# A change to a kernel

A Trainium2 kernel in raw Bass. Each change is traced through the code before it is run; then its result is given, and at the end why.

## The inputs

From the reference program:

~~~python
kernel_name = 'mk_gnn_preln_d1_gnn_r64_ae5e61'
~~~

The reference program's inputs, by name, type and shape:

~~~text
x: float32 [50000, 256]
src: int32 [75000]
dst: int32 [75000]
L0_gnn_Wq: float32 [256, 256]
L0_gnn_Wk: float32 [256, 256]
L0_gnn_Wv: float32 [256, 256]
L0_gnn_Wo_w: float32 [256, 256]
L0_gnn_Wo_b: float32 [256]
L0_gnn_ln1_g: float32 [256]
L0_gnn_ln1_b: float32 [256]
L0_gnn_ln2_g: float32 [256]
L0_gnn_ln2_b: float32 [256]
L0_gnn_ffn_w1: float32 [256, 512]
L0_gnn_ffn_b1: float32 [512]
L0_gnn_ffn_w2: float32 [512, 256]
L0_gnn_ffn_b2: float32 [256]
~~~

## The kernel

This version passes the check below. Parts that the changes do not touch are left out, as marked.

~~~python
from contextlib import ExitStack
import concourse.bass as bass
from concourse import mybir
P = 128
FEAT = 256
HEADS = 8
HEAD = FEAT // HEADS
HID = 512
KH = FEAT // P
HM = HID // P
GT = 4
SGT = 8
SGN = SGT * P
QS = FEAT + HEADS
# ... lines 15 to 29 left out
def program(nc, x, src, dst, Wq, Wk, Wv, Wo, Wo_b, g1, b1, g2, b2, W1, fb1, W2, fb2, out):
    N = x.shape[0]
    E = src.shape[0]
    SG = -(-N // SGN)
    T = SG * SGT
    T0 = T - SGT
    LAP = SG * SGN - N
    NB = -(-T // P)
    NT = NB * P
    W = E // P + 4
    assert T + SGT <= NT and N < 65535 and N >= SGN and T0 * P < 32768 * 4
    qs_d = nc.dram_tensor("qs_table", [N, QS], fp32).ap()
    kv_d = nc.dram_tensor("kv_table", [N, 2 * FEAT], fp32).ap()
# ... lines 43 to 46 left out
    with outer:
        keep = lambda n, s, d=fp32: outer.enter_context(nc.sbuf_tensor(n, s, d))
        ident = keep("ident", [P, P])
        colf = keep("colf", [P, P])
        idx_src = keep("idx_src", [P, NT], u32)
        idx_dst = keep("idx_dst", [P, NT], u32)
        slot_dst = keep("slot_dst", [P, NT])
        tile_row = keep("tile_row", [P, NT])
        sself = keep("sself", [P, T, HEADS])
        rstd_all = keep("rstd_all", [P, T])
        nbias_all = keep("nbias_all", [P, T])
# ... lines 58 to 64 stand in the diff
        b1col = keep("b1col", [P, KH])
        with ExitStack() as early:
            wqkv = [early.enter_context(nc.sbuf_tensor(f"wqkv{k}", [P, KH, 3 * FEAT], fp32r)) for k in range(2)]
# ... lines 68 to 71 left out
def tensors(nc, stack):
    return (lambda n, s, d=fp32: stack.enter_context(nc.sbuf_tensor(n, s, d)),
            lambda n, s, d=fp32: stack.enter_context(nc.psum_tensor(n, s, d)),
            lambda n: stack.enter_context(nc.semaphore(n)))
def prepare(nc, env):
    (x, src, dst, ident, colf, idx_src, idx_dst, slot_dst, flag, vec, hb1, b1col, ep_src, ep_dst) = (
        env[k] for k in "x src dst ident colf idx_src idx_dst slot_dst flag vec hb1 b1col ep_src ep_dst".split())
    N, E, T, T0, LAP, NB, NT, W = (env[k] for k in "N E T T0 LAP NB NT W".split())
    PADS = (W + 1) * P - E
# ... lines 81 to 87 stand in the diff
        padd = sb("padd", [1, PADS], i32)
        pads = sb("pads", [1, PADS], i32)
        coli = sb("coli", [P, P], i32)
# ... lines 91 to 93 left out
        rowf = env["tile_row"]
# ... lines 95 to 106 left out
        first = sb("first", [P, 1])
# ... lines 108 to 121 left out
        vb = sb("vb", [P, NB, WIN])
        mi = sb("mi", [P, NB, WIN], i32)
        vi = sb("vi", [P, NB, WIN], i32)
# ... lines 125 to 131 stand in the diff
        consts = sem("constants_made")
        wiped = sem("windows_wiped")
        padded = sem("edges_padded")
        edges = sem("edges_loaded")
        own = sem("dve_own")
        cmp_ready = sem("compare_ready")
        coarse_ready = sem("coarse_ready")
# ... lines 139 to 157 left out
            sp.dma_start(dn[:, :], ep_dst[1:W * P + 1].rearrange("(p c) -> p c", p=P)).then_inc(edges, 16)
            sp.dma_start(se[:, :], ep_src[0:W * P].rearrange("(p c) -> p c", p=P)).then_inc(edges, 16)
        @block.scalar
# ... lines 161 to 171 stand in the diff
            nc.gpsimd.memset(pads[:, :], PAD_SRC).then_inc(consts, 1)
            nc.gpsimd.memset(ident[:, :], 0.0)
            nc.gpsimd.memset(ones[:, :], 1.0)
# ... lines 175 to 179 left out
            nc.gpsimd.affine_select(out=ident[:, :], in_=ident[:, :], compare_op=ALU.not_equal, fill=1.0,
# ... lines 181 to 202 left out
        def _(pe):
            pe.wait_ge(cmp_ready, 1)
            pe.wait_ge(consts, 2)
            for h in range(2):
                for k in range(NB):
# ... lines 208 to 213 stand in the diff
            pe.wait_ge(consts, 3)
            for q, buf in enumerate((va, vb)):
                for k in range(NB):
                    tr = nc.tensor.transpose(pt[q][:, k * P:(k + 1) * P], buf[:, k, 0:P], ident[:, :])
            tr.then_inc(slots_turned, 1)
        @block.vector
        def _(v):
            done = [0]
            def seq(ins):
                done[0] += 1
                ins.then_inc(own, 1)
                v.wait_ge(own, done[0])
            v.wait_ge(consts, 2)
            seq(nc.vector.tensor_copy(colf[:, :], coli[:, :]))
# ... lines 228 to 237 left out
            seq(nc.vector.tensor_copy(first[:, :], de[:, 0:1]))
            seq(nc.vector.tensor_scalar(cmpm[:, 0, :], rowf[:, :], first[:, 0:1], None, ALU.is_gt))
            seq(nc.vector.tensor_scalar(rowl[:, :], rowf[:, :], float(P), None, ALU.add))
            nc.vector.tensor_scalar(cmpm[:, 1, :], rowl[:, :], first[:, 0:1], None, ALU.is_gt).then_inc(cmp_ready, 1)
# ... lines 242 to 248 left out
            seq(nc.vector.tensor_scalar(coarse[:, :], pc[:, 0:2 * NB], -1.0, 0.0, ALU.add, ALU.max))
# ... lines 250 to 264 left out
            seq(nc.vector.tensor_tensor(cnt[:, 0:NB], start[:, 1, :], start[:, 0, :], ALU.subtract))
# ... lines 266 to 268 left out
            seq(nc.vector.tensor_scalar(tot[:, 0:1], pc[0:1, 64:65], float(P * W), None, ALU.is_equal))
            seq(nc.vector.tensor_scalar(tot[:, 1:2], pc[0:1, 65:66], float(N), None, ALU.is_equal))
            seq(nc.vector.tensor_scalar(tot[:, 2:3], pc[0:1, 66:67], 0.0, None, ALU.is_equal))
# ... lines 272 to 280 stand in the diff
            v.wait_ge(win_loaded, 16 * 6 * NB)
            seq(nc.vector.tensor_tensor(dl[:, :, :], wdst[:, :, :], bp[:, 0, :].unsqueeze(2).broadcast_to([P, NB, WIN]), ALU.subtract))
# ... lines 283 to 292 left out
            seq(nc.vector.tensor_tensor(vb[:, :, :], dl[:, :, :], off[:, :].unsqueeze(2).broadcast_to([P, NB, WIN]), ALU.add))
# ... lines 294 to 313 left out
            nc.vector.tensor_copy(idx_src[:, :], pt[0][:, 0:NT])
            seq(nc.vector.tensor_copy(slot_dst[:, :], pt[1][:, 0:NT]))
# ... lines 316 to 318 left out
def inverse_deviation(nc, v, own, base, stat, tmp, tmpi, rstd, nbias):
# ... lines 320 to 322 left out
    nc.vector.tensor_tensor(diff, mean_e, mean_o, ALU.subtract).then_inc(own, 1)
# ... lines 324 to 343 left out
def project(nc, env):
    x, qs_d, kv_d, ident, sself, rstd_all, nbias_all, wqkv = (
        env[k] for k in "x qs_d kv_d ident sself rstd_all nbias_all wqkv".split())
    N, SG = env["N"], env["SG"]
    with ExitStack() as stack:
        sb, ps, sem = tensors(nc, stack)
# ... lines 350 to 360 left out
        tp = [ps(f"tp{k}", [P, 512]) for k in range(KH)]
# ... lines 362 to 369 left out
        h_ready = sem("h_ready")
# ... lines 371 to 380 left out
        def rows(i, b):
            first = (N - SGN) if isinstance(i, int) and i == SG - 1 else i * SGN
            return bass.ds(first + b * GT * P, GT * P)
        def every(eng, body):
            body(0)
            with eng.Fori(1, SG - 1) as i:
                body(i)
            body(SG - 1)
        @block.sync
        def _(sp):
            def load(i, b):
                if not (isinstance(i, int) and i == 0):
                    sp.wait_ge(h_ready, 2 * i + b - 1)
                sp.dma_start(xg[b][:, :, :], x[rows(i, b), :].rearrange("(j p) c -> p j c", p=P)).then_inc(x_loaded[b], 16)
            def store(i, b):
                sp.wait_ge(score_ready, 2 * i + b + 1)
                sp.dma_start(qs_d[rows(i, b), :].rearrange("(j p) c -> p j c", p=P), qs[b][:, :, :]).then_inc(qs_stored[b], 16)
                sp.wait_ge(kv_ready, GT * (2 * i + b + 1))
                sp.dma_start(kv_d[rows(i, b), :].rearrange("(j p) c -> p j c", p=P), kv[b][:, :, :]).then_inc(kv_stored[b], 16)
# ... lines 400 to 424 left out
        def _(v):
            def norm(i, b, t):
# ... lines 427 to 432 left out
                if not (isinstance(i, int) and i == 0):
                    v.wait_ge(h_ready, g - 1)
# ... lines 435 to 437 left out
                nc.vector.tensor_copy(nbias_all[:, bass.ds(t, GT)], nbias[b][:, :]).then_inc(norm_ready, 1)
            def low(i, b):
                g = 2 * i + b
                for k in range(KH):
                    v.wait_ge(hi_ready, KH * g + k + 1)
                    nc.vector.tensor_tensor(ht[b][1][:, k, :], tp[k][:, :], ht[b][0][:, k, :].bitcast(fp32),
                                            ALU.subtract).then_inc(lo_ready, 1)
# ... lines 445 to 455 left out
            def body(i):
                final = isinstance(i, int) and i == SG - 1
                for b in range(2):
                    if not (final and b == 1):
                        low(*((i, 1) if b == 0 else (i + 1, 0)))
                    if not final:
                        norm(i + 1, b, SGT * (i + 1) + GT * b)
                    scores(i, b, SGT * i + GT * b)
# ... lines 464 to 468 left out
        def _(act):
            def make_h(i, b):
                g = 2 * i + b
                act.wait_ge(norm_ready, g + 1)
                if not (isinstance(i, int) and i == 0):
                    act.wait_ge(turned, KH * (g - 1))
# ... lines 475 to 477 left out
                ins.then_inc(h_ready, 1)
            def high(i, b):
# ... lines 480 to 482 left out
                for k in range(KH):
                    act.wait_ge(turned, KH * g + k + 1)
                    nc.scalar.activation(ht[b][0][:, k, :], tp[k][:, :], ACT.Copy).then_inc(hi_ready, 1)
            def stage(i, b):
# ... lines 487 to 490 left out
                for j in range(GT):
                    act.wait_ge(projected, GT * g + j + 1)
                    nc.scalar.activation(kv[b][:, j, :], kvp[j][:, :], ACT.Copy).then_inc(kv_ready, 1)
                    if j % 2:
                        nc.scalar.activation(qs[b][:, j - 1:j + 1, 0:FEAT], qp[j // 2][:, :, :], ACT.Copy).then_inc(q_ready, 1)
            def body(i):
                final = isinstance(i, int) and i == SG - 1
                for b in range(2):
                    if not (final and b == 1):
                        high(*((i, 1) if b == 0 else (i + 1, 0)))
                    if not final:
                        make_h(i + 1, b)
                    stage(i, b)
# ... lines 504 to 508 left out
        def _(pe):
            def turn(i, b):
                g = 2 * i + b
                pe.wait_ge(h_ready, g + 1)
                for k in range(KH):
                    if not (isinstance(i, int) and i == 0 and b == 0):
                        pe.wait_ge(lo_ready, KH * (g - 1) + k + 1)
# ... lines 516 to 518 left out
            def multiply(i, b):
                g = 2 * i + b
                pe.wait_ge(lo_ready, KH * (g + 1))
                for j in range(GT):
# ... lines 523 to 527 left out
                    for k in range(KH):
                        for a, w in ((0, 0), (0, 1), (1, 0)):
                            lhs = ht[b][a][:, k, j * P:(j + 1) * P]
                            nc.tensor.matmul(qp[j // 2][:, j % 2, :], lhs, wqkv[w][:, k, 0:FEAT], start=n == 0, stop=n == 5)
                            mm = nc.tensor.matmul(kvp[j][:, :], lhs, wqkv[w][:, k, FEAT:3 * FEAT], start=n == 0, stop=n == 5)
                            n += 1
                    mm.then_inc(projected, 1)
            def body(i):
                for b in range(2):
                    if isinstance(i, int) and i == 0 and b == 0:
                        turn(0, 0)
                    nxt = (i, 1) if b == 0 else (i + 1, 0)
                    if not (isinstance(i, int) and i == SG - 1 and b == 1):
                        turn(*nxt)
                    multiply(i, b)
            every(pe, body)
def general(nc, env):
    (ident, colf, tile_row, idx_src, idx_dst, slot_dst, sself, flag, qs_d, kv_d, ep_src, ep_dst, agg_d) = (
        env[k] for k in "ident colf tile_row idx_src idx_dst slot_dst sself flag qs_d kv_d ep_src ep_dst agg_d".split())
    N, E, T, T0, LAP = (env[k] for k in "N E T T0 LAP".split())
    C = -(-E // P)
    with ExitStack() as stack:
        sb, ps, sem = tensors(nc, stack)
# ... lines 551 to 597 left out
        def walk(eng, chunk, before=None, after=None):
# ... lines 599 to 608 left out
        def _(sp):
            need = sp.value_load(flag[0:1, 0:1], min_val=0, max_val=1)
            with sp.If(need > 0):
# ... lines 612 to 623 left out
                sp.dma_start(kv_d[:, FEAT:2 * FEAT], agg_d).then_inc(rewritten, 16)
# ... lines 625 to 660 left out
        def _(pe):
            need = pe.value_load(flag[0:1, 0:1], min_val=0, max_val=1)
            with pe.If(need > 0):
                def chunk(s, t, c, second):
# ... lines 665 to 670 left out
                    else:
                        pe.wait_ge(hot_ready, n + 1)
                        nc.tensor.transpose(otp[:, 0:P], ehot[:, :], ident[:, :]).then_inc(hot_turned, 1)
# ... lines 674 to 679 left out
        def _(v):
            need = v.value_load(flag[0:1, 0:1], min_val=0, max_val=1)
            with v.If(need > 0):
                def before(t):
                    v.wait_ge(tile_own, TILE_STEPS * t + 1)
                    nc.vector.tensor_copy(base[:, :], tile_row[:, bass.ds(t, 1)]).then_inc(tile_own, 1)
                def chunk(s, t, c, second):
# ... lines 687 to 690 left out
                    nc.vector.tensor_tensor(rel[:, :], ids[:, 1:2], base[:, :], ALU.subtract).then_inc(own, 1)
# ... lines 692 to 694 left out
                    if not second:
                        nc.vector.tensor_scalar(ehot[:, :], colf[:, :], rel[:, 0:1], None, ALU.is_equal).then_inc(own, 1)
# ... lines 697 to 699 left out
                        nc.vector.tensor_tensor(spread[:, :, :], ehot[:, :].unsqueeze(1).broadcast_to([P, HEADS, P]),
                                                pos[:, :].unsqueeze(2).broadcast_to([P, HEADS, P]), ALU.mult).then_inc(spread_ready, 1)
# ... lines 702 to 708 left out
                    else:
                        nc.vector.tensor_scalar(ehot[:, :], colf[:, :], rel[:, 0:1], None, ALU.is_equal).then_inc(hot_ready, 1)
# ... lines 711 to 714 left out
                        nc.vector.tensor_tensor(score[:, :], score[:, :], mep[:, 0:HEADS], ALU.subtract).then_inc(own, 1)
# ... lines 716 to 718 left out
                        nc.vector.tensor_tensor(wm[:, 0:FEAT].rearrange("p (h d) -> p h d", d=HEAD),
                                                ekv[:, FEAT:2 * FEAT].rearrange("p (h d) -> p h d", d=HEAD),
                                                wm[:, FEAT:QS].unsqueeze(2).broadcast_to([P, HEADS, HEAD]), ALU.mult).then_inc(wm_ready, 1)
# ... lines 722 to 725 left out
                def after(t, row):
# ... lines 727 to 732 left out
                    nc.vector.tensor_tensor(res[:, :].rearrange("p (h d) -> p h d", d=HEAD),
                                            acc[:, 0:FEAT].rearrange("p (h d) -> p h d", d=HEAD),
                                            inv[:, :].unsqueeze(2).broadcast_to([P, HEADS, HEAD]), ALU.mult).then_inc(res_ready, 1)
                    v.wait_ge(res_ready, t + 1)
                    nc.vector.memset(gmax[:, :], 0.0)
                    nc.vector.memset(acc[:, :], 0.0).then_inc(tile_own, 1)
                nc.vector.memset(gmax[:, :], 0.0)
# ... lines 740 to 748 stand in the diff
    with ExitStack() as stack:
        sb, ps, sem = tensors(nc, stack)
        isrc = sb("isrc", [P, SGT], u32)
        idst = sb("idst", [P, SGT], u32)
        qg = sb("qg", [P, SGT, QS])
        kvg = sb("kvg", [P, SGT, 2 * FEAT])
        qk = sb("qk", [P, SGT, FEAT])
        tin = sb("tin", [P, 4, SGT, HEADS])
# ... lines 757 to 767 left out
        pslot = sb("pslot", [P, SGT, HEADS])
        sel = sb("sel", [P, SGT, 2, HEADS])
        hot = sb("hot", [P, SGT, P])
        msg = sb("msg", [P, SGT, FEAT])
        alone = sb("alone", [P, 3, SGT, HEADS])
        pself = sb("pself", [P, SGT, HEADS])
# ... lines 774 to 777 left out
        hres = sb("hres", [P, GT, FEAT])
        agg = sb("agg", [P, GT, FEAT])
        at = [sb(f"at{k}", [P, KH, GT * P], fp32r) for k in range(2)]
        mid = sb("mid", [P, GT, FEAT])
# ... lines 782 to 788 stand in the diff
        tmpi = [sb(f"tmpi_of{k}", [P, GT], i32) for k in range(2)]
        rstd = [sb(f"rstd_of{k}", [P, GT]) for k in range(2)]
        nbias = [sb(f"nbias_of{k}", [P, GT]) for k in range(2)]
        tp = [ps(f"tq{k}", [P, 512]) for k in range(KH)]
        segp = [ps(f"segp{k}", [P, 2, FEAT]) for k in range(2)]
        yp = [ps(f"yp{k}", [P, 2, FEAT]) for k in range(2)]
        hp = ps("hp", [P, 512])
        ap = ps("ap", [P, 512])
        chunk_bank = [hp, tp[0], tp[1], hp]
# ... lines 798 to 812 left out
        msg_ready = sem("messages_ready")
# ... lines 814 to 816 left out
        h_ready = sem("h_again")
# ... lines 818 to 821 left out
        agg_ready = sem("agg_ready")
        agg_turned = sem("agg_turned")
        at_hi = sem("at_high")
        at_lo = sem("at_low")
# ... lines 826 to 840 stand in the diff
        fin_ready = sem("out_ready")
        block = stack.enter_context(nc.Block())
        ATT = 21
        def is_first(i, b=0):
            return isinstance(i, int) and i == 0 and b == 0
        def is_last(i):
            return isinstance(i, int) and i == SG - 1
        def before(i, b):
            return (i, 0, 2 * i) if b else (i - 1, 1, 2 * i - 1)
        def every(eng, body):
            body(0)
            with eng.Fori(1, SG - 1) as i:
                body(i)
            body(SG - 1)
        def rows(i, b):
            first = (N - SGN) if is_last(i) else i * SGN
            return bass.ds(first + b * GT * P, GT * P)
        @block.sync
        def _(sp):
            def load(i, b):
                g = 2 * i + b
                if not (isinstance(i, int) and i == 0):
                    sp.wait_ge(h_ready, g - 1)
                    sp.wait_ge(xb_ready, g - 1)
                sp.dma_start(xg[b][:, :, :], x[rows(i, b), :].rearrange("(j p) c -> p j c", p=P)).then_inc(x_loaded[b], 16)
                if not (isinstance(i, int) and i == 0):
                    sp.wait_ge(agg_ready, 2 * (g - 1))
                sp.dma_start(vrow[b][:, :, :], kv_d[rows(i, b), FEAT:2 * FEAT].rearrange("(j p) c -> p j c", p=P)).then_inc(v_loaded[b], 16)
            def store(i, b):
                sp.wait_ge(fin_ready, 2 * i + b + 1)
                sp.dma_start(out[rows(i, b), :].rearrange("(j p) c -> p j c", p=P), fin[b][:, :, :]).then_inc(stored[b], 16)
            for b in range(2):
# ... lines 873 to 887 stand in the diff
            store(SG - 2, 1)
            for b in range(2):
                sp.wait_ge(stored[b], 16 * SG)
            store(SG - 1, 0)
            store(SG - 1, 1)
            for b in range(2):
                sp.wait_ge(stored[b], 16 * (SG + 1))
# ... lines 895 to 902 stand in the diff
                        bounds_check=top_row, oob_is_err=False).then_inc(gathered, 16)
                    nc.gpsimd.indirect_dma_start(
                        out=kvg[:, t, :], out_offset=None, in_=kv_d,
                        in_offset=bass.IndirectOffsetOnAxis(ap=isrc[:, t:t + 1], axis=0),
                        bounds_check=top_row, oob_is_err=False).then_inc(gathered, 16)
            def weigh_own(i, b):
                pool.wait_ge(v_loaded[b], 16 * (i + 1))
                pool.wait_ge(pself_ready, i + 1)
# ... lines 911 to 961 stand in the diff
                g = 2 * i + b
                act.wait_ge(nrm_ready, g + 1)
                act.wait_ge(x_loaded[b], 16 * (i + 1))
                if not is_first(i, b):
                    act.wait_ge(mid_sum, 2 * g)
                for j in range(GT):
                    ins = nc.scalar.activation(hres[:, j, :], xg[b][:, j, :], ACT.Relu, bias=nrm[b][:, 1, j:j + 1],
                                               scale=nrm[b][:, 0, j:j + 1])
                ins.then_inc(h_ready, 1)
            def gelus(gp, first):
# ... lines 972 to 982 stand in the diff
                    act.wait_ge(agg_turned, KH * g + k + 1)
                    if not is_first(i, b) and k == 0:
                        act.wait_ge(wo_done, 2 * g)
                    nc.scalar.activation(at[0][:, k, :], tp[k][:, :], ACT.Copy).then_inc(at_hi, 1)
# ... lines 987 to 990 left out
            def norm1(i, b):
                act.wait_ge(n1_own, (LN_STEPS + 1) * (2 * i + b + 1))
                for j in range(GT):
                    ins = nc.scalar.activation(mid[:, j, :], mid[:, j, :], ACT.Identity, bias=nbias[0][:, j:j + 1], scale=rstd[0][:, j:j + 1])
                ins.then_inc(z1_ready, 1)
            def mid_high(i, b):
                g = 2 * i + b
                for k in range(KH):
# ... lines 999 to 1005 stand in the diff
                    ins = nc.scalar.activation(fin[bp][:, j, :], fin[bp][:, j, :], ACT.Identity, bias=nbias[1][:, j:j + 1], scale=rstd[1][:, j:j + 1])
                ins.then_inc(z2_ready, 1)
            exps(0)
            h_again(0, 0)
            def body(i):
                for b in range(2):
                    _, bp, gp = before(i, b)
                    if not is_first(i, b):
                        gelus(gp, is_first(i))
                    agg_high(i, b)
                    if b == 1 and not is_last(i):
                        exps(i + 1)
                    norm1(i, b)
                    mid_high(i, b)
                    if not is_first(i, b):
                        norm2(gp, bp)
                    if b == 0:
                        h_again(i, 1)
                    elif not is_last(i):
                        h_again(i + 1, 0)
            every(act, body)
# ... lines 1027 to 1029 left out
        def _(v):
            def stage_norm(i, b):
                g = 2 * i + b
                if not (isinstance(i, int) and i == 0):
                    v.wait_ge(h_ready, g - 1)
                nc.vector.tensor_copy(nrm[b][:, 0, :], rstd_all[:, bass.ds(SGT * i + GT * b, GT)])
                nc.vector.tensor_copy(nrm[b][:, 1, :], nbias_all[:, bass.ds(SGT * i + GT * b, GT)]).then_inc(nrm_ready, 1)
            def att_scores(i):
                v.wait_ge(gathered, 16 * 2 * SGT * (i + 1))
                if not is_first(i):
# ... lines 1040 to 1046 left out
            def att_max(i):
# ... lines 1048 to 1054 left out
                nc.vector.tensor_scalar(alone[:, 0, :, :], sself[:, bass.ds(SGT * i, SGT), :], 0.0, None, ALU.min).then_inc(att_own, 1)
# ... lines 1056 to 1062 left out
                nc.vector.tensor_tensor(less[:, 1, :], own_t[:, :], top[:, :], ALU.subtract).then_inc(less_ready, 1)
# ... lines 1064 to 1084 left out
            def att_messages(i):
# ... lines 1086 to 1093 left out
                for t in range(SGT):
                    nc.vector.tensor_scalar(hot[:, t, :], colf[:, :], tin[:, 2, t, 0:1], None, ALU.is_equal)
                nc.vector.tensor_copy(isrc[:, :], idx_src[:, bass.ds(SGT * i + SGT, SGT)])
                nc.vector.tensor_copy(idst[:, :], idx_dst[:, bass.ds(SGT * i + SGT, SGT)])
                v.wait_ge(att_own, c + 1)
                nc.vector.tensor_tensor(
                    msg[:, :, :].rearrange("p t (h d) -> p t h d", d=HEAD),
                    kvg[:, :, FEAT:2 * FEAT].rearrange("p t (h d) -> p t h d", d=HEAD),
                    pslot[:, :, :].unsqueeze(3).broadcast_to([P, SGT, HEADS, HEAD]), ALU.mult).then_inc(msg_ready, 1)
            def att_own_weights(i):
# ... lines 1104 to 1110 left out
                if not is_first(i):
                    v.wait_ge(vself_ready, 2 * i)
                nc.vector.tensor_tensor(pself[:, :, :], alone[:, 2, :, :], got[:, :, 0, :], ALU.add).then_inc(pself_ready, 1)
            def sum_agg(i, b):
                g = 2 * i + b
                v.wait_ge(vself_ready, g + 1)
                if not is_first(i, b):
                    v.wait_ge(agg_turned, KH * g)
                for k in range(2):
                    v.wait_ge(seg_done, 2 * g + k + 1)
                    nc.vector.tensor_tensor(agg[:, 2 * k:2 * k + 2, :], segp[k][:, :, :], vrow[b][:, 2 * k:2 * k + 2, :], ALU.add).then_inc(agg_ready, 1)
            def agg_low(i, b):
                g = 2 * i + b
                for k in range(KH):
                    v.wait_ge(at_hi, KH * g + k + 1)
                    nc.vector.tensor_tensor(at[1][:, k, :], tp[k][:, :], at[0][:, k, :].bitcast(fp32), ALU.subtract).then_inc(at_lo, 1)
            def sum_mid(i, b):
                g = 2 * i + b
# ... lines 1129 to 1138 stand in the diff
                ins.then_inc(n1_own, 1)
                v.wait_ge(n1_own, (LN_STEPS + 1) * g + 1)
                inverse_deviation(nc, v, n1_own, (LN_STEPS + 1) * g + 1, stat[0], tmp[0], tmpi[0], rstd[0][:, :], nbias[0][:, :])
# ... lines 1142 to 1155 stand in the diff
                for k in range(2):
                    v.wait_ge(ffn_done, 2 * gp + k + 1)
                    nc.vector.tensor_tensor(fin[bp][:, 2 * k:2 * k + 2, :], yp[k][:, :, :], res2[bp][:, 2 * k:2 * k + 2, :], ALU.add).then_inc(fin_sum, 1)
            def finish_group(ip, bp, gp):
                v.wait_ge(fin_sum, 2 * gp + 2)
# ... lines 1161 to 1163 left out
                c = (LN_STEPS + 2) * gp
                v.wait_ge(n2_own, c + 1)
                inverse_deviation(nc, v, n2_own, c + 1, stat[1], tmp[1], tmpi[1], rstd[1][:, :], nbias[1][:, :])
                v.wait_ge(z2_ready, gp + 1)
                nc.vector.tensor_tensor(fin[bp][:, :, :], fin[bp][:, :, :], vec[:, G2, :].unsqueeze(1).broadcast_to([P, GT, FEAT]),
                                        ALU.mult).then_inc(n2_own, 1)
                v.wait_ge(n2_own, c + LN_STEPS + 2)
                v.wait_ge(xb_ready, gp + 1)
                nc.vector.tensor_tensor(fin[bp][:, :, :], fin[bp][:, :, :], xb[bp][:, :, :], ALU.add).then_inc(fin_ready, 1)
# ... lines 1173 to 1175 left out
            nc.vector.tensor_copy(isrc[:, :], idx_src[:, 0:SGT])
            nc.vector.tensor_copy(idst[:, :], idx_dst[:, 0:SGT])
# ... lines 1178 to 1185 left out
            def body(i):
                for b in range(2):
                    ip, bp, gp = before(i, b)
                    if b == 0:
                        stage_norm(i, 1)
                    elif not is_last(i):
                        stage_norm(i + 1, 0)
                    attend = b == 1 and not is_last(i)
                    sum_agg(i, b)
                    agg_low(i, b)
                    if attend:
                        att_max(i + 1)
                    sum_mid(i, b)
                    if attend:
                        att_weights(i + 1)
                    scale_mid(i, b)
                    if attend:
                        att_messages(i + 1)
                    if not is_first(i, b):
                        sum_fin(ip, bp, gp)
                    mid_low(i, b)
                    if not is_first(i, b):
                        finish_group(ip, bp, gp)
                    if b == 0 and not is_last(i):
                        att_scores(i + 1)
                    if attend:
                        att_own_weights(i + 1)
            every(v, body)
# ... lines 1214 to 1216 left out
        def _(pe):
            def product(out_ap, pairs):
                n = 0
                for lhs, rhs in pairs:
                    for a, c in ((0, 0), (0, 1), (1, 0)):
                        mm = nc.tensor.matmul(out_ap, lhs[a], rhs[c], start=n == 0, stop=n == 3 * len(pairs) - 1)
                        n += 1
                return mm
            def turn_scores(i):
                pe.wait_ge(tin_ready, i + 1)
                if not is_first(i):
                    pe.wait_ge(pself_ready, i)
                for k in range(3):
                    tr = nc.tensor.transpose(ap[:, k * P:(k + 1) * P], tin[:, k:k + 2, :, :].rearrange("p k t h -> p (k t h)"), ident[:, :])
                tr.then_inc(tin_turned, 1)
            def turn_weights(i):
                pe.wait_ge(tback_ready, i + 1)
                for k in range(3):
                    tr = nc.tensor.transpose(ap[:, k * SH:k * SH + P], tback[:, k, :], ident[:, :])
                tr.then_inc(tback_turned, 1)
            def select_loops(i):
                pe.wait_ge(msg_ready, i + 1)
                for t in range(SGT):
                    mm = nc.tensor.matmul(ap[:, 256 + 16 * t:272 + 16 * t], hot[:, t, :],
                                          sel[:, t, :, :].rearrange("p s h -> p (s h)"), start=True, stop=True)
                mm.then_inc(sel_turned, 1)
            def segments(i, b):
                g = 2 * i + b
# ... lines 1245 to 1251 stand in the diff
            def turn_agg(i, b):
                g = 2 * i + b
                pe.wait_ge(agg_ready, 2 * g + 2)
                if not is_first(i, b):
                    pe.wait_ge(gelu_done, HM * g - 1)
                for k in range(KH):
                    for j in range(GT):
                        tr = nc.tensor.transpose(tp[k][:, j * P:(j + 1) * P], agg[:, j, k * P:(k + 1) * P], ident[:, :])
                    tr.then_inc(agg_turned, 1)
            def project_out(i, b):
# ... lines 1262 to 1276 stand in the diff
                        tr = nc.tensor.transpose(tp[k][:, j * P:(j + 1) * P], mid[:, j, k * P:(k + 1) * P], ident[:, :])
                    tr.then_inc(mid_turned, 1)
            def hidden(gp, first):
                pe.wait_ge(ot_lo, KH * (gp + 1))
                for m in range(HM):
                    if m == 3:
                        pe.wait_ge(gelu_done, HM * gp + 1)
                    elif m == 0 and not first:
                        pe.wait_ge(gelu_done, HM * gp)
# ... lines 1286 to 1299 stand in the diff
            def body(i):
                for b in range(2):
                    ip, bp, gp = before(i, b)
                    attend = b == 1 and not is_last(i)
# ... lines 1304 to 1326 stand in the diff
    import numpy as np
    import concourse.bacc as bacc
# ... lines 1329 to 1340 left out
~~~

## The check

Each version is built for the chip and then run in the instruction-level simulator with its race detector on. The run must end, and the outputs must be finite and agree with the reference within bounds. A version can fail by a data race, a semaphore race, a deadlock, NaN or inf, wrong values, a read of memory that it has not written, or a refusal by the build. The simulator fills memory that was never written with NaN and refuses most reads of bytes that still belong to an earlier tile.

## Change 1, to the kernel above

~~~diff
--- before.py
+++ after.py
@@ -58,7 +58,7 @@
         flag = keep("flag", [1, 1], i32)
         wo = [keep(f"wo{k}", [P, KH, FEAT], fp32r) for k in range(2)]
         w1 = [keep(f"w1{k}", [P, KH, HID], fp32r) for k in range(2)]
-        w2 = [keep(f"w2{k}", [P, HM, FEAT], fp32r) for k in range(2)]
+        w2 = keep("w2", [P, HM, FEAT])
         vec = keep("vec", [P, 6, FEAT])
         WOB, G1, B1, G2, B2, FB2 = range(6)
         hb1 = keep("hb1", [P, HM])
@@ -81,7 +81,7 @@
     SPLIT = next(d for d in range(16, 0, -1) if E % d == 0)
     weights = [(env["Wq"], env["wqkv"], 0, FEAT), (env["Wk"], env["wqkv"], FEAT, FEAT),
                (env["Wv"], env["wqkv"], 2 * FEAT, FEAT), (env["Wo"], env["wo"], 0, FEAT),
-               (env["W1"], env["w1"], 0, HID), (env["W2"], env["w2"], 0, FEAT)]
+               (env["W1"], env["w1"], 0, HID)]
     with ExitStack() as stack:
         sb, ps, sem = tensors(nc, stack)
         raw = [sb(f"raw{i}", [P, w.shape[0] // P, w.shape[1]]) for i, (w, _, _, _) in enumerate(weights)]
@@ -125,7 +125,10 @@
         vo = sb("vo", [P, NB, WIN], i32)
         hole = sb("hole", [P, NB, WIN], i32)
         tot = sb("tot", [1, 4])
+        g1col = sb("g1col", [P, KH])
+        bias_ready = sem("hidden_bias_ready")
         pc = ps("pc", [P, 512])
+        pb = ps("pb", [P, 512])
         pt = [ps("pt0", [P, 512]), ps("pt1", [P, 512])]
         loaded = sem("weights_loaded")
         vecs = sem("vectors_loaded")
@@ -161,11 +164,13 @@
         def _(act):
             for i, (w, _, _, _) in enumerate(weights):
                 act.dma_start(raw[i][:, :, :], w.rearrange("(k p) n -> p k n", p=P)).then_inc(loaded, 16)
+            act.dma_start(env["w2"][:, :, :], env["W2"].rearrange("(k p) n -> p k n", p=P)).then_inc(loaded, 16)
             for i, v in enumerate([env["Wo_b"], env["g1"], env["b1"], env["g2"], env["b2"], env["fb2"]]):
                 act.dma_start(vec[:, i, :], v.partition_broadcast(P)).then_inc(vecs, 16)
             act.dma_start(hb1[:, :], env["fb1"].rearrange("(m p) -> p m", p=P), allow_slow_non_contiguous=True).then_inc(vecs, 16)
             act.dma_start(b1col[:, :], env["b1"].rearrange("(m p) -> p m", p=P), allow_slow_non_contiguous=True).then_inc(vecs, 16)
-            act.wait_ge(vecs, 16 * 8)
+            act.dma_start(g1col[:, :], env["g1"].rearrange("(m p) -> p m", p=P), allow_slow_non_contiguous=True).then_inc(vecs, 16)
+            act.wait_ge(vecs, 16 * 9)
         @block.gpsimd
         def _(pool):
             nc.gpsimd.memset(padd[:, :], PAD_DST)
@@ -208,6 +213,13 @@
                     c = h * NB + k
                     mm = nc.tensor.matmul(pc[:, c:c + 1], cmpm[:, h, k * P:(k + 1) * P], ones[:, 0:1], start=True, stop=True)
             mm.then_inc(coarse_ready, 1)
+            pe.wait_ge(loaded, 16 * (len(weights) + 1))
+            pe.wait_ge(vecs, 16 * 9)
+            for m in range(HM):
+                for k in range(KH):
+                    mm = nc.tensor.matmul(pb[:, m:m + 1], raw[4][:, k, m * P:(m + 1) * P], b1col[:, k:k + 1],
+                                          start=k == 0, stop=k == KH - 1)
+            mm.then_inc(bias_ready, 1)
             pe.wait_ge(sums_ready, 1)
             nc.tensor.matmul(pc[:, 64:67], ones[:, :], sums[:, :], start=True, stop=True).then_inc(tot_ready, 1)
             pe.wait_ge(slots_ready, 1)
@@ -272,9 +284,13 @@
             seq(nc.vector.tensor_tensor(tot[:, 0:1], tot[:, 0:1], tot[:, 1:2], ALU.mult))
             seq(nc.vector.tensor_tensor(tot[:, 0:1], tot[:, 0:1], tot[:, 2:3], ALU.mult))
             seq(nc.vector.tensor_scalar(flag[:, :], tot[:, 0:1], -1.0, 1.0, ALU.mult, ALU.add))
-            v.wait_ge(vecs, 16 * 8)
+            v.wait_ge(vecs, 16 * 9)
             seq(nc.vector.tensor_tensor(vec[:, 5, :], vec[:, 5, :], vec[:, 2, :], ALU.add))
-            v.wait_ge(loaded, 16 * len(weights))
+            v.wait_ge(loaded, 16 * (len(weights) + 1))
+            v.wait_ge(bias_ready, 1)
+            seq(nc.vector.tensor_tensor(hb1[:, :], hb1[:, :], pb[:, 0:HM], ALU.add))
+            for k in range(KH):
+                seq(nc.vector.tensor_scalar(raw[4][:, k, :], raw[4][:, k, :], g1col[:, k:k + 1], None, ALU.mult))
             for i, (_, parts, c, n) in enumerate(weights):
                 seq(nc.vector.tensor_copy(parts[0][:, :, c:c + n], raw[i][:, :, :]))
                 seq(nc.vector.tensor_tensor(parts[1][:, :, c:c + n], raw[i][:, :, :], parts[0][:, :, c:c + n].bitcast(fp32), ALU.subtract))
@@ -740,9 +756,9 @@
                 nc.vector.memset(acc[:, :], 0.0).then_inc(tile_own, 1)
                 walk(v, chunk, before, after)
 def finish(nc, env):
-    (x, out, qs_d, kv_d, ident, colf, idx_src, idx_dst, slot_dst, sself, rstd_all, nbias_all, wo, w1, w2, vec, hb1, b1col) = (
+    (x, out, qs_d, kv_d, ident, colf, idx_src, idx_dst, slot_dst, sself, rstd_all, nbias_all, wo, w1, w2, vec, hb1) = (
         env[k] for k in ("x out qs_d kv_d ident colf idx_src idx_dst slot_dst sself rstd_all nbias_all "
-                         "wo w1 w2 vec hb1 b1col").split())
+                         "wo w1 w2 vec hb1").split())
     N, SG = env["N"], env["SG"]
     WOB, G1, B1, G2, B2, FB2 = range(6)
     SH = SGT * HEADS
@@ -782,7 +798,6 @@
         ot = [sb(f"ot{k}", [P, KH, GT * P], fp32r) for k in range(2)]
         res2 = [sb(f"res2{b}", [P, GT, FEAT]) for b in range(2)]
         hid = sb("hid", [P, HM, GT * P])
-        hd = [sb(f"hd{k}", [P, HM, GT * P], fp32r) for k in range(2)]
         fin = [sb(f"fin{b}", [P, GT, FEAT]) for b in range(2)]
         stat = [sb(f"stat_of{k}", [P, GT, 6]) for k in range(2)]
         tmp = [sb(f"tmp_of{k}", [P, 5, GT]) for k in range(2)]
@@ -826,15 +841,13 @@
         wo_done = sem("projected_out")
         mid_sum = sem("residual_summed")
         z1_ready = sem("normed1")
-        mid_ready = sem("mid_ready")
+        mid_scaled = sem("mid_scaled")
         mid_turned = sem("mid_turned")
         ot_hi = sem("ot_high")
         ot_lo = sem("ot_low")
         res2_ready = sem("residual2_ready")
         chunk_done = sem("hidden_chunk")
         gelu_done = sem("gelu_done")
-        hd_hi = sem("hidden_high")
-        hd_lo = sem("hidden_low")
         ffn_done = sem("ffn_done")
         fin_sum = sem("residual2_summed")
         z2_ready = sem("normed2")
@@ -873,15 +886,11 @@
                 sp.sem_inc(stored[b], 16)
             load(0, 0)
             load(0, 1)
-            load(1, 0)
-            store(0, 0)
-            with sp.Fori(1, SG - 2) as i:
-                load(i, 1)
-                store(i - 1, 1)
+            with sp.Fori(0, SG - 2) as i:
                 load(i + 1, 0)
                 store(i, 0)
-            load(SG - 2, 1)
-            store(SG - 3, 1)
+                load(i + 1, 1)
+                store(i, 1)
             load(SG - 1, 0)
             store(SG - 2, 0)
             load(SG - 1, 1)
@@ -895,8 +904,8 @@
         @block.gpsimd
         def _(pool):
             top_row = pool.to_reg(N - 1)
-            def gather(i):
-                for t in range(SGT):
+            def gather(i, half):
+                for t in range(GT * half, GT * half + GT):
                     nc.gpsimd.indirect_dma_start(
                         out=qg[:, t, :], out_offset=None, in_=qs_d,
                         in_offset=bass.IndirectOffsetOnAxis(ap=idst[:, t:t + 1], axis=0),
@@ -911,51 +920,48 @@
                 vh = vrow[b][:, :, :].rearrange("p j (h d) -> p (j h) d", d=HEAD)
                 ph = pself[:, GT * b:GT * b + GT, :].rearrange("p j h -> p (j h)").unsqueeze(2).broadcast_to([P, GT * HEADS, HEAD])
                 nc.gpsimd.tensor_tensor(vh, vh, ph, ALU.mult).then_inc(vself_ready, 1)
-            def residuals(i, b):
-                g = 2 * i + b
-                pool.wait_ge(h_ready, g + 1)
+            def first_residual(i, b):
+                pool.wait_ge(h_ready, 2 * i + b + 1)
                 nc.gpsimd.tensor_tensor(hres[:, :, :], hres[:, :, :], vec[:, WOB, :].unsqueeze(1).broadcast_to([P, GT, FEAT]),
                                         ALU.add).then_inc(hres_ready, 1)
+            def last_residual(i, b):
                 pool.wait_ge(x_loaded[b], 16 * (i + 1))
                 if not (isinstance(i, int) and i == 0):
-                    pool.wait_ge(fin_ready, g - 1)
+                    pool.wait_ge(fin_ready, 2 * i + b - 1)
                 nc.gpsimd.tensor_tensor(xb[b][:, :, :], xg[b][:, :, :], vec[:, B2, :].unsqueeze(1).broadcast_to([P, GT, FEAT]),
                                         ALU.add).then_inc(xb_ready, 1)
-            def hidden_low(gp):
-                for m in range(HM):
-                    pool.wait_ge(hd_hi, HM * gp + m + 1)
-                    nc.gpsimd.tensor_tensor(hd[1][:, m, :], hid[:, m, :], hd[0][:, m, :].bitcast(fp32), ALU.subtract).then_inc(hd_lo, 1)
             def second_residual(i, b):
-                g = 2 * i + b
-                pool.wait_ge(mid_ready, g + 1)
-                if not (isinstance(i, int) and i == 0):
-                    pool.wait_ge(fin_sum, 2 * (g - 1))
-                nc.gpsimd.tensor_tensor(res2[b][:, :, :], mid[:, :, :], vec[:, FB2, :].unsqueeze(1).broadcast_to([P, GT, FEAT]),
+                pool.wait_ge(mid_scaled, 2 * i + b + 1)
+                nc.gpsimd.tensor_tensor(res2[b][:, :, :], res2[b][:, :, :], vec[:, FB2, :].unsqueeze(1).broadcast_to([P, GT, FEAT]),
                                         ALU.add).then_inc(res2_ready, 1)
             nc.gpsimd.memset(qg[:, :, :], 0.0)
             nc.gpsimd.memset(kvg[:, :, :], 0.0).then_inc(cleared, 1)
             pool.wait_ge(cleared, 2)
-            gather(0)
+            gather(0, 0)
+            gather(0, 1)
+            pool.wait_ge(msg_ready, 1)
             weigh_own(0, 0)
+            gather(1, 0)
             def body(i):
-                for b in range(2):
-                    if b == 0 and not is_last(i):
-                        pool.wait_ge(msg_ready, i + 1)
-                        residuals(i, b)
-                        gather(i + 1)
-                        if not is_first(i, b):
-                            hidden_low(before(i, b)[2])
-                    else:
-                        if not is_first(i, b):
-                            hidden_low(before(i, b)[2])
-                        residuals(i, b)
-                    second_residual(i, b)
-                    if b == 0:
-                        weigh_own(i, 1)
-                    elif not is_last(i):
-                        weigh_own(i + 1, 0)
-            every(pool, body)
-            hidden_low(2 * SG - 1)
+                first_residual(i, 0)
+                if not is_last(i):
+                    gather(i + 1, 1)
+                last_residual(i, 0)
+                second_residual(i, 0)
+                weigh_own(i, 1)
+                first_residual(i, 1)
+                last_residual(i, 1)
+                second_residual(i, 1)
+                if not is_last(i):
+                    pool.wait_ge(msg_ready, i + 2)
+                    weigh_own(i + 1, 0)
+            body(0)
+            gather(2, 0)
+            with pool.Fori(1, SG - 2) as i:
+                body(i)
+                gather(i + 2, 0)
+            body(SG - 2)
+            body(SG - 1)
         @block.scalar
         def _(act):
             def h_again(i, b):
@@ -972,11 +978,8 @@
                 for m in range(HM):
                     act.wait_ge(chunk_done, HM * gp + m + 1)
                     if not first and m == 0:
-                        act.wait_ge(hd_lo, HM * gp)
                         act.wait_ge(ffn_done, 2 * gp)
                     nc.scalar.activation(hid[:, m, :], chunk_bank[m][:, :], ACT.Gelu, bias=hb1[:, m:m + 1]).then_inc(gelu_done, 1)
-                    act.wait_ge(gelu_done, HM * gp + m + 1)
-                    nc.scalar.activation(hd[0][:, m, :], hid[:, m, :], ACT.Copy).then_inc(hd_hi, 1)
             def agg_high(i, b):
                 g = 2 * i + b
                 for k in range(KH):
@@ -999,7 +1002,7 @@
                     act.wait_ge(mid_turned, KH * g + k + 1)
                     if not is_first(i, b) and k == 0:
                         act.wait_ge(chunk_done, HM * g)
-                    nc.scalar.activation(ot[0][:, k, :], tp[k][:, :], ACT.Identity, bias=b1col[:, k:k + 1]).then_inc(ot_hi, 1)
+                    nc.scalar.activation(ot[0][:, k, :], tp[k][:, :], ACT.Copy).then_inc(ot_hi, 1)
             def norm2(gp, bp):
                 act.wait_ge(n2_own, (LN_STEPS + 2) * gp + LN_STEPS + 1)
                 for j in range(GT):
@@ -1129,10 +1132,10 @@
                 v.wait_ge(hres_ready, g + 1)
                 if not is_first(i, b):
                     v.wait_ge(mid_turned, KH * g)
-                    v.wait_ge(res2_ready, g)
+                    v.wait_ge(mid_scaled, g)
                 for k in range(2):
                     v.wait_ge(wo_done, 2 * g + k + 1)
-                    nc.vector.tensor_tensor(mid[:, 2 * k:2 * k + 2, :], yp[k][:, :, :], hres[:, 2 * k:2 * k + 2, :], ALU.add).then_inc(mid_sum, 1)
+                    nc.vector.tensor_tensor(mid[:, 2 * k:2 * k + 2, :], segp[k][:, :, :], hres[:, 2 * k:2 * k + 2, :], ALU.add).then_inc(mid_sum, 1)
                 v.wait_ge(mid_sum, 2 * g + 2)
                 for j in range(GT):
                     ins = nc.vector.bn_stats(stat[0][:, j, :], mid[:, j, :])
@@ -1142,14 +1145,15 @@
             def scale_mid(i, b):
                 g = 2 * i + b
                 v.wait_ge(z1_ready, g + 1)
-                nc.vector.tensor_tensor(mid[:, :, :], mid[:, :, :], vec[:, G1, :].unsqueeze(1).broadcast_to([P, GT, FEAT]),
-                                        ALU.mult).then_inc(mid_ready, 1)
+                if not (isinstance(i, int) and i == 0):
+                    v.wait_ge(fin_sum, 2 * (g - 1))
+                nc.vector.tensor_tensor(res2[b][:, :, :], mid[:, :, :], vec[:, G1, :].unsqueeze(1).broadcast_to([P, GT, FEAT]),
+                                        ALU.mult).then_inc(mid_scaled, 1)
             def mid_low(i, b):
                 g = 2 * i + b
                 for k in range(KH):
                     v.wait_ge(ot_hi, KH * g + k + 1)
-                    nc.vector.scalar_tensor_tensor(ot[1][:, k, :], tp[k][:, :], b1col[:, k:k + 1], ot[0][:, k, :].bitcast(fp32),
-                                                   ALU.add, ALU.subtract).then_inc(ot_lo, 1)
+                    nc.vector.tensor_tensor(ot[1][:, k, :], tp[k][:, :], ot[0][:, k, :].bitcast(fp32), ALU.subtract).then_inc(ot_lo, 1)
             def sum_fin(ip, bp, gp):
                 v.wait_ge(res2_ready, gp + 1)
                 v.wait_ge(stored[bp], 16 * (ip + 1))
@@ -1245,7 +1249,7 @@
                 pe.wait_ge(msg_ready, i + 1)
                 for j in range(GT):
                     if j % 2 == 0 and not is_first(i, b):
-                        pe.wait_ge(agg_ready, 2 * (g - 1) + j // 2 + 1)
+                        pe.wait_ge(mid_sum, 2 * (g - 1) + j // 2 + 1)
                     mm = nc.tensor.matmul(segp[j // 2][:, j % 2, :], hot[:, GT * b + j, :], msg[:, GT * b + j, :], start=True, stop=True)
                     if j % 2:
                         mm.then_inc(seg_done, 1)
@@ -1262,15 +1266,13 @@
                 g = 2 * i + b
                 pe.wait_ge(at_lo, KH * (g + 1))
                 for j in range(GT):
-                    if j % 2 == 0 and not (is_first(i, b) or (is_first(i) and b == 1)):
-                        pe.wait_ge(fin_sum, 2 * (g - 2) + j // 2 + 1)
-                    mm = product(yp[j // 2][:, j % 2, :],
+                    mm = product(segp[j // 2][:, j % 2, :],
                                  [([at[a][:, k, j * P:(j + 1) * P] for a in range(2)], [wo[a][:, k, :] for a in range(2)]) for k in range(KH)])
                     if j % 2:
                         mm.then_inc(wo_done, 1)
             def turn_mid(i, b):
                 g = 2 * i + b
-                pe.wait_ge(mid_ready, g + 1)
+                pe.wait_ge(z1_ready, g + 1)
                 for k in range(KH):
                     pe.wait_ge(at_lo, KH * g + k + 1)
                     for j in range(GT):
@@ -1286,14 +1288,17 @@
                     product(chunk_bank[m][:, :],
                             [([w1[a][:, k, m * P:(m + 1) * P] for a in range(2)], [ot[a][:, k, :] for a in range(2)])
                              for k in range(KH)]).then_inc(chunk_done, 1)
-            def feed(gp, k2, g_mid):
-                if k2 == 0:
-                    pe.wait_ge(hd_lo, HM * (gp + 1))
-                pe.wait_ge(mid_sum, 2 * g_mid + k2 + 1)
-                for j in (2 * k2, 2 * k2 + 1):
-                    mm = product(yp[k2][:, j % 2, :],
-                                 [([hd[a][:, m, j * P:(j + 1) * P] for a in range(2)], [w2[a][:, m, :] for a in range(2)]) for m in range(HM)])
-                mm.then_inc(ffn_done, 1)
+            def feed(gp, tiles, first=False):
+                for j in tiles:
+                    if j == 0:
+                        pe.wait_ge(gelu_done, HM * (gp + 1))
+                    if j % 2 == 0 and not first:
+                        pe.wait_ge(fin_sum, 2 * (gp - 1) + j // 2 + 1)
+                    for m in range(HM):
+                        mm = nc.tensor.matmul(yp[j // 2][:, j % 2, :], hid[:, m, j * P:(j + 1) * P], w2[:, m, :],
+                                              start=m == 0, stop=m == HM - 1)
+                    if j % 2:
+                        mm.then_inc(ffn_done, 1)
             turn_scores(0)
             turn_weights(0)
             select_loops(0)
@@ -1304,23 +1309,24 @@
                     segments(i, b)
                     if not is_first(i, b):
                         hidden(gp, is_first(i))
+                    if attend:
+                        turn_scores(i + 1)
                     turn_agg(i, b)
+                    if not is_first(i, b):
+                        feed(gp, (0,), is_first(i))
                     project_out(i, b)
                     if not is_first(i, b):
-                        feed(gp, 0, gp + 1)
+                        feed(gp, (1, 2), is_first(i))
                     if attend:
                         turn_weights(i + 1)
                     if not is_first(i, b):
-                        feed(gp, 1, gp + 1)
+                        feed(gp, (3,))
                     turn_mid(i, b)
-                    if b == 0 and not is_last(i):
-                        turn_scores(i + 1)
                     if attend:
                         select_loops(i + 1)
             every(pe, body)
             hidden(2 * SG - 1, False)
-            feed(2 * SG - 1, 0, 2 * SG - 1)
-            feed(2 * SG - 1, 1, 2 * SG - 1)
+            feed(2 * SG - 1, range(GT))
 _INS = ["x", "src", "dst", "L0_gnn_Wq", "L0_gnn_Wk", "L0_gnn_Wv", "L0_gnn_Wo_w", "L0_gnn_Wo_b", "L0_gnn_ln1_g",
         "L0_gnn_ln1_b", "L0_gnn_ln2_g", "L0_gnn_ln2_b", "L0_gnn_ffn_w1", "L0_gnn_ffn_b1", "L0_gnn_ffn_w2", "L0_gnn_ffn_b2"]
 def kernel(**inputs):
~~~

### Trace

1. The hunks, in order.
   - `w2` becomes one fp32 [P,HM,FEAT]. `W2` leaves `weights`.
   - `prepare` gains `g1col`, `bias_ready` and PSUM tile `pb`, a direct DMA into `w2`, and a ninth `vecs` DMA.
   - PE multiplies `raw[4]` by `b1col` into `pb`. DVE adds `pb` to `hb1` and scales `raw[4]` by `g1col`.
   - `finish` drops `b1col`, `hd`, `hd_hi` and `hd_lo`. `mid_ready` becomes `mid_scaled`.
   - The SP loop is rolled differently.
   - Pool gathers by halves, splits the residuals and drops `hidden_low`.
   - ACT drops the high copies and the b1 bias.
   - DVE: `sum_mid` reads `segp`, `scale_mid` writes `res2[b]`, and `mid_low` is a plain subtract.
   - PE: `project_out` writes `segp`, `feed` is fp32 per tile, and `turn_scores` moves.

2. `prepare`, arithmetic. Index 4 of `weights` is still W1 (Wq, Wk, Wv, Wo, W1).
   - The old FFN input was z·g1+b1. The new one is z @ (g1·W1) + (fb1 + W1ᵀb1).
   - `g1col` and `b1col` use "(m p) -> p m" and `raw` uses "(k p) n -> p k n", so row k·128+p matches in each.
   - The residual is z·g1 + `vec[FB2]`, and `vec[5]` already has b1 added.
   - The algebra agrees.

3. `prepare`, order. Is `raw[4]` scaled while PE reads it?
   - PE waits `loaded` 16·6 (five weights and W2) and `vecs` 16·9, both full totals.
   - DVE waits `bias_ready` before it touches `pb` or `raw[4]`, and each scale goes through `seq`, so the split copies come later.
   - PE now waits for the DMAs ahead of `sums_ready`. Those DMAs wait on nothing from PE or DVE, so no cycle arises.
   - The `pb` groups finish column by column. The Trainium skill's PSUM page says a starting matmul clears bits, not data, so finished columns survive.
   - PSUM holds `pc`, `pb`, `pt0` and `pt1`, four banks.
   - The direct DMA fills `w2` under its own name before the DVE wait on `loaded`.

4. SP order. The old sequence was load 00, 01, 10, store 00, then load(1,1), store(0,1), load(2,0), store(1,0), and so on. The new loop at i=0 gives load 10, store 00, load 11, store 01, and at i=1 gives load 20, store 10. The last trip, SG-3, ends with store(SG-3,1), followed by load(SG-1,0). The sequence is identical, and `i + 1` is at least 1, so the guarded waits apply correctly.

5. Gathers. Can `gather(i+2,0)` overwrite rows still in use, or fill `gathered` early?
   - It follows `pool.wait_ge(msg_ready, i + 2)`, so `att_messages(i+1)` has read `kvg` and refreshed `isrc` and `idst`.
   - `att_scores(i+1)` passed its wait of 256(i+2) before that, so no later increment could have met it.
   - `gather(i+1,1)` runs in `body(i)`, after the earlier wait for `msg_ready` i+1. Its index columns are not rewritten until `att_messages(i+1)`, which follows the full `gathered` count.
   - First trips: gather(1,0) after `msg_ready` 1, gather(1,1) in body(0), then gather(2,0).
   - End: the loop's i=SG-3 issues gather(SG-1,0), and body(SG-2) issues gather(SG-1,1). Each half is issued once.

6. Does Pool's new order close a cycle? In `body(i)`:
   - first_residual(i,0) needs `h_ready` 2i+1, from ACT at the end of (i-1,1).
   - last_residual(i,0) needs `fin_ready` 2i-1, from DVE's finish_group(2i-2) in half 2i-1.
   - second_residual(i,0) needs `mid_scaled` 2i+1, after which weigh_own(i,1) frees sum_agg(i,1).
   - DVE reaches `scale_mid` after `sum_mid`, which of Pool's steps in `body(i)` needs only first_residual(i,0).
   - last_residual(i,1) needs `fin_ready` 2i, from finish_group(2i-1) in half (i,0).
   - weigh_own(i+1,0) needs `pself_ready` i+2. That in turn needs `vself_ready` 2(i+1), given by weigh_own(i,1), already passed.
   - finish_group(gp) needs `xb_ready` gp+1, given one or more steps earlier.
   - Every edge points back.

7. `segp` now serves two products. Two PE writes and two DVE reads alternate on each bank.
   - segments(g) waits `mid_sum` 2(g-1)+j//2+1, for example 1 then 2 at g=1.
   - `project_out(g)` comes after `turn_agg`, which waits `agg_ready` 2g+2, so both `sum_agg` reads are over.
   - `sum_mid` waits `wo_done` 2g+k+1, raised after j=1 or j=3, so PE is then in the other bank.
   - Each instruction has one PSUM operand. No unordered pair remains.

8. `yp` and `hid`.
   - feed(gp,(0,)) waits `gelu_done` 4(gp+1) and `fin_sum` 2gp-1. j=2 waits `fin_sum` 2gp.
   - For gp=0, `is_first(0)` is true, so both yield waits are skipped on a fresh bank. At gp=1 the values are 1 and 2, raised by sum_fin(0) in half 1.
   - `project_out` stands between j=0 and j=1 but writes another bank. Each `m` chain is uninterrupted, with start at m=0 and stop at m=3.
   - `ffn_done` rises twice per group, matching 2gp+k+1.
   - gelus(gp) reuses `hid` after `ffn_done` 2gp. This replaces the removed `hd_lo` wait, since feed reads `hid` itself.
   - Both operands are fp32, of 128 and 256 columns. The three-term fp32r split gives way to fp32 products, and no narrower dtype enters.

9. `mid` and `res2`. Could `mid` be overwritten while something still reads it?
   - `sum_mid(g)` waits `mid_turned` KH·g and `mid_scaled` g, covering PE and DVE. Pool no longer reads `mid`.
   - turn_mid waits `z1_ready`, and ACT does not rewrite `mid` until the next `n1_own`.
   - scale_mid(g) waits `fin_sum` 2(g-1), so sum_fin(g-2) has read the same `res2[b]`, after its `res2_ready` g-1. Pool's in-place addition waits `mid_scaled`.
   - These accesses are chained.

10. `tp` and `ot`.
    - turn_agg waits `gelu_done` HM·g-1, so chunks 1 and 2 have left `tp`.
    - turn_mid waits `at_lo`; hidden waits `ot_lo`; `mid_high` waits `chunk_done` HM·g before rewriting `ot[0]`.
    - The b1 term left both `ot` halves together.

11. `turn_scores(i+1)` now follows hidden in half (i,1). It needs `tin_ready` i+2 from att_scores at DVE's end of (i,0), which uses Pool's gathers and finish_group(2i-1), fed by PE in (i,0).
    - `pself_ready` i+1 shows that `ap` was consumed by att_own_weights(i).
    - `att_max` follows sum_agg and agg_low on DVE. PE issues turn_agg right after turn_scores, so agg_low can proceed.
    - turn_weights follows project_out, so DVE can pass `sum_mid` before `att_weights`. feed tile 3 then precedes `sum_fin`.
    - The body of `att_weights` is left out, but its place on the queue is unchanged.

12. Epilogue and space. feed(2SG-1, range(4)) increments `ffn_done` twice, the count that DVE's sum waits for. `hd` (16 KiB), one `w2` half and one `raw` go, against 8 bytes for `g1col`, so SBUF shrinks.

13. Weighing. No fault appeared. The riskiest new access is `project_out` into `segp`, closed by `pe.wait_ge(agg_ready, 2 * g + 2)` on one side and by the `mid_sum` wait in `segments` on the other. The residual doubt lies in left-out lines. The forecast is a pass.

Verdict before the run: it passes the check (chance of passing: 87 in 100).

### Result

The version passed the check.

## Why change 1 passed

A near version failed with a data race:

~~~text
PsumBankConflict: PSUM bank conflict (core 0): DVE READ(pc) and the earlier PE WRITE(pc) both use PSUM bank 0, partitions 0-31, and nothing orders them: the earlier instruction is PE instruction #16 and engine DVE is only synchronized with PE instructions through #8.
Prior Instruction I-222 :  PE Matmult out=[dt.float32@pc_set+99:[[512, 128], [1, 1]]] in=[dt.float32@b1col_set+1:[[2, 128], [1, 1]], dt.float32@raw4_set+896:[[1024, 128], [1, 128]]] start_tensor_calc=False stop_tensor_calc=True tile_size=(128, 128) tile_position=(0, 0)  update:S[hidden_bias_ready]++1
[cut]
~~~

From that version to this one:

~~~diff
--- before.py
+++ after.py
@@ -129,4 +129,5 @@
         bias_ready = sem("hidden_bias_ready")
         pc = ps("pc", [P, 512])
+        pb = ps("pb", [P, 512])
         pt = [ps("pt0", [P, 512]), ps("pt1", [P, 512])]
         loaded = sem("weights_loaded")
@@ -217,5 +218,5 @@
             for m in range(HM):
                 for k in range(KH):
-                    mm = nc.tensor.matmul(pc[:, 96 + m:97 + m], raw[4][:, k, m * P:(m + 1) * P], b1col[:, k:k + 1],
+                    mm = nc.tensor.matmul(pb[:, m:m + 1], raw[4][:, k, m * P:(m + 1) * P], b1col[:, k:k + 1],
                                           start=k == 0, stop=k == KH - 1)
             mm.then_inc(bias_ready, 1)
@@ -288,5 +289,5 @@
             v.wait_ge(loaded, 16 * (len(weights) + 1))
             v.wait_ge(bias_ready, 1)
-            seq(nc.vector.tensor_tensor(hb1[:, :], hb1[:, :], pc[:, 96:96 + HM], ALU.add))
+            seq(nc.vector.tensor_tensor(hb1[:, :], hb1[:, :], pb[:, 0:HM], ALU.add))
             for k in range(KH):
                 seq(nc.vector.tensor_scalar(raw[4][:, k, :], raw[4][:, k, :], g1col[:, k:k + 1], None, ALU.mult))
~~~

The easiest place to break was the new bias product on PE. It runs right after the coarse counts, whose results DVE reads from `pc`: `coarse` is formed from `pc[:, 0:2 * NB]`. The columns that `tot` reads, from `pc[0:1, 64:65]` onward, come from the `sums` product, which PE issues only after the bias matmuls. PE raises `coarse_ready` and then goes straight on to the bias matmuls once the loads have landed; nothing makes it wait for DVE's reads.

The line that keeps this right is `pb = ps("pb", [P, 512])`: 512 fp32 is one 2 KiB bank, so PE writes a bank of its own. DVE reads it only after `v.wait_ge(bias_ready, 1)`.

The near version wrote `pc[:, 96 + m:97 + m]`. Its message names a DVE read of `pc` and PE instruction #16, whose output is `pc_set+99`, that is m = 3, the last bias matmul, which carries `hidden_bias_ready`. DVE was synchronized only through #8. The columns differ, but the bank is the same. The message does not quote the DVE read; it is likely the `coarse` one, since the HM·KH = 8 bias matmuls end at #16, which makes #8 the last coarse matmul, the one that carries `coarse_ready`.

The rule is in the message and in the Trainium skill's PSUM page: two engines on one bank and quadrant must be ordered, disjoint columns included.

On a chip. No chip run of this version is shown, and a pass in the simulator leaves that open.

The trace in hindsight. The forecast was right. Step 3 decided the nearest risk, but only in part: it ordered `raw[4]` and `pb` by `bias_ready` and counted "`pc`, `pb`, `pt0` and `pt1`, four banks", without saying that PE runs ahead of DVE's reads of `pc`, which is why the separate bank matters.

Step 13 named `project_out` into `segp` as the riskiest access; that one is closed by `agg_ready` and `mid_sum`, as step 7 shows.

Step 12 holds: `hd` was two tiles of 4·512 fp32r, 8 KiB each per partition, so 16 KiB in all, and `g1col` takes 8 bytes; `pb` is PSUM and does not count there.

Step 11 rested on left-out `att_weights` and `att_max` lines. The pass settles those doubts for the simulator.

To carry over. When a change adds a matmul whose result another engine reads, check by PSUM bank and quadrant, not by column, whether that engine may still be reading earlier results there while PE runs ahead; a separate bank or quadrant, or a wait, must stand between them.
